# A change to a kernel

A Trainium2 kernel in raw Bass. Each change is traced through the code before it is run; then its result is given, and at the end why.

## The inputs

From the reference program:

~~~python
kernel_name = 'mk_flamingo_gated_d4_seqx_r8_579d6e'
~~~

The reference program's inputs, by name, type and shape:

~~~text
x: float32 [4, 256, 128]
ctx_1024: float32 [4, 64, 128]
mask_Bx1x1xS2_ff0: float32 [4, 1, 1, 64]
mask_SxS_bc0: bool [256, 256]
g_xattn: float32 [4]
g_ffn: float32 [4]
L0_xattn_query_kernel: float32 [16, 128, 64]
L0_xattn_key_kernel: float32 [16, 128, 64]
L0_xattn_value_kernel: float32 [16, 128, 64]
L0_xattn_projection_kernel: float32 [16, 64, 128]
L0_xattn_projection_bias: float32 [128]
L0_ffn_W1: float32 [512, 128]
L0_ffn_b1: float32 [512]
L0_ffn_W2: float32 [128, 512]
L0_ffn_b2: float32 [128]
L0_ffn_scale: float32 []
L1_xattn_WQ: float32 [128, 1024]
L1_xattn_bQ: float32 [1024]
L1_xattn_WK: float32 [128, 1024]
L1_xattn_bK: float32 [1024]
L1_xattn_WV: float32 [128, 1024]
L1_xattn_bV: float32 [1024]
L1_xattn_WO: float32 [1024, 128]
L1_xattn_bO: float32 [128]
L1_ffn_expert_tokens: float32 [8, 128]
L1_ffn_W1: float32 [8, 128, 512]
L1_ffn_b1: float32 [8, 512]
L1_ffn_W2: float32 [8, 512, 512]
L1_ffn_b2: float32 [8, 512]
L1_ffn_W3: float32 [8, 512, 128]
L1_ffn_b3: float32 [8, 128]
L2_xattn_Wq: float32 [128, 128]
L2_xattn_bq: float32 [128]
L2_xattn_Wk: float32 [128, 128]
L2_xattn_bk: float32 [128]
L2_xattn_Wv: float32 [128, 128]
L2_xattn_bv: float32 [128]
L2_ffn_gate_w: float32 [8, 128]
L2_ffn_gate_up_proj: float32 [8, 1024, 128]
L2_ffn_down_proj: float32 [8, 128, 512]
L3_xattn_Wq: float32 [128, 128]
L3_xattn_Wk: float32 [128, 128]
L3_xattn_Wv: float32 [128, 128]
L3_xattn_hist_W: float32 [128, 256]
L3_xattn_hist_b: float32 [256]
L3_xattn_hist_ln_g: float32 [256]
L3_xattn_hist_ln_b: float32 [256]
L3_xattn_ctx_W1: float32 [256, 64]
L3_xattn_ctx_b1: float32 [64]
L3_xattn_ctx_W2: float32 [64, 1]
L3_xattn_ctx_b2: float32 [1]
L3_xattn_kg_W1: float32 [256, 128]
L3_xattn_kg_b1: float32 [128]
L3_xattn_kg_ln_g: float32 [128]
L3_xattn_kg_ln_b: float32 [128]
L3_xattn_kg_W2: float32 [128, 144]
L3_xattn_kg_b2: float32 [144]
L3_xattn_proj_W: float32 [128, 128]
L3_xattn_proj_b: float32 [128]
L3_ffn_router_w: float32 [8, 128]
L3_ffn_gate_w: float32 [8, 128, 256]
L3_ffn_up_w: float32 [8, 128, 256]
L3_ffn_down_w: float32 [8, 256, 128]
~~~

## The kernel

This version passes the check below. Parts that the changes do not touch are left out, as marked.

~~~python
import numpy as np
import concourse.bass as bass
from concourse import mybir
from contextlib import ExitStack, nullcontext
F32 = mybir.dt.float32
BF16 = mybir.dt.bfloat16
I32 = mybir.dt.int32
U32 = mybir.dt.uint32
U8 = mybir.dt.uint8
ALU = mybir.AluOpType
ACT = mybir.ActivationFunctionType
AX = mybir.AxisListType.X
# ... lines 13 to 15 left out
NT = T // P
C = 64
EPS = 1e-5
class Tally:
    def __init__(self, sem):
        self.sem, self.n, self.top, self.mark = sem, 0, None, 0
    def add(self, instruction, by=1):
        instruction.then_inc(self.sem, by)
        self.n += by
        return instruction
# ... lines 26 to 32 left out
    def wait(self, engine):
        engine.wait_ge(self.sem, self.now())
class Together:
    current = None
    def __init__(self, nc):
        self.nc, self.scopes, self.block = nc, [], nc.Block()
    def __enter__(self):
        Together.current = self
        self.opened = self.block.__enter__()
        return self.opened
    def __exit__(self, *error):
        Together.current = None
        self.block.__exit__(*error)
        for scope in reversed(self.scopes):
            scope.free()
class Scope:
    def __init__(self, nc, name):
        self.nc, self.name, self.stack, self.sems = nc, name, ExitStack(), []
    def __enter__(self):
        self.stack.__enter__()
        if Together.current:
            Together.current.scopes.append(self)
        return self
    def __exit__(self, *error):
        if not Together.current:
# ... lines 58 to 76 left out
    def block(self):
        return nullcontext(Together.current.opened) if Together.current else self.nc.Block()
def row(ap):
    return ap.rearrange("(a n) -> a n", a=1)
def setup(nc, a, keep, heads0):
    with Scope(nc, "setup") as s:
        gates_raw = s.sb("gates_raw", [P, 2 * B])
        ctx = s.sb("ctx", [P, 2, D])
        ps = s.psum("ps", [P, 2, 512])
        ctx_loaded, gates_loaded = s.sem("ctx_loaded"), s.sem("gates_loaded")
        zeroed, identity_made, ctx_turned = s.sem("zeroed"), s.sem("identity_made"), s.sem("ctx_turned")
        ctx_kept, gates_made, half_made = s.sem("ctx_kept"), s.sem("gates_made"), s.sem("half_made")
        with s.block() as block:
            @block.sync
            def _(sp):
                sp.dma_start(ctx[:], a["ctx_1024"].rearrange("(u b) k d -> (b k) u d", u=2)).then_inc(ctx_loaded, 16)
                sp.dma_start(gates_raw[:, 0:B], row(a["g_xattn"]).to_broadcast([P, B])).then_inc(gates_loaded, 16)
                sp.dma_start(gates_raw[:, B:2 * B], row(a["g_ffn"]).to_broadcast([P, B])).then_inc(gates_loaded, 16)
                sp.dma_start(keep.x[:], a["x"].rearrange("b (u p) d -> p (b u) d", p=P)).then_inc(keep.x_loaded, 16)
                heads0.load(sp)
            @block.gpsimd
            def _(pool):
                pool.iota(keep.iota[:], pattern=[[1, P]], base=0, channel_multiplier=0,
                          allow_small_or_imprecise_dtypes=True)
                pool.iota(keep.iota_tiles[:], pattern=[[P, NT]], base=0, channel_multiplier=0,
                          allow_small_or_imprecise_dtypes=True)
                pool.iota(keep.token[:], pattern=[[P, NT]], base=0, channel_multiplier=1,
                          allow_small_or_imprecise_dtypes=True)
                pool.memset(keep.identity[:], 0.0).then_inc(zeroed, 1)
                pool.memset(keep.neg_half[:], -0.5).then_inc(half_made, 1)
                pool.wait_ge(zeroed, 1)
                pool.affine_select(out=keep.identity[:], in_=keep.identity[:], compare_op=ALU.not_equal, fill=1.0,
                                   base=0, pattern=[[-1, P]], channel_multiplier=1).then_inc(identity_made, 1)
            @block.scalar
            def _(act):
                act.wait_ge(gates_loaded, 32)
                act.activation(keep.gates[:], gates_raw[:], ACT.Tanh).then_inc(gates_made, 1)
            @block.tensor
            def _(pe):
                pe.wait_ge(ctx_loaded, 16)
                pe.wait_ge(identity_made, 1)
                for u in range(2):
                    pe.transpose(ps[:, u, 0:P], ctx[:, u, :], keep.identity[:]).then_inc(ctx_turned, 1)
            @block.vector
            def _(dve):
                for u in range(2):
                    dve.wait_ge(ctx_turned, u + 1)
                    dve.tensor_copy(keep.ctx_t[:, u * P:(u + 1) * P], ps[:, u, 0:P]).then_inc(ctx_kept, 1)
class RowStats:
    def __init__(self, keep, s):
        self.keep = keep
        self.stats, self.moments = s.sb("stats", [P, NT, 6]), s.sb("moments", [P, NT, 2])
        self.var_eps, self.rstd = s.sb("var_eps", [P, NT]), s.sb("rstd", [P, NT])
        self.stats_made, self.moments_made = s.sem("stats_made"), s.sem("moments_made")
        self.var_ready, self.rstd_ready = s.sem("var_ready"), s.sem("rstd_ready")
# ... lines 132 to 138 stand in the diff
        dve.wait_ge(self.moments_made, NT)
        dve.tensor_scalar(self.var_eps[:], self.moments[:, :, 1], EPS, None, ALU.add).then_inc(self.var_ready, 1)
    def gpsimd(self, pool):
        pool.wait_ge(self.var_ready, 1)
        pool.tensor_tensor(self.rstd[:], self.var_eps[:], self.keep.neg_half[:, 0:NT], ALU.pow)\
            .then_inc(self.rstd_ready, 1)
class HeadWeights:
    def __init__(self, s, weights, biases, out_bias):
        self.weights, self.biases, self.out_bias = weights, biases, out_bias
        self.wq, self.wk, self.wv = (s.sb(n, [P, 16 * C]) for n in ("wq", "wk", "wv"))
        self.wo = s.sb("wo", [P, 8, D])
        self.bias_rows = s.sb("bias_rows", [24, P])
        self.out_bias_rows = s.sb("out_bias_rows", [P, D])
        self.loaded, self.bias_loaded = s.sem("loaded"), s.sem("bias_loaded")
        self.out_bias_loaded, self.wo_loaded = s.sem("out_bias_loaded"), s.sem("wo_loaded")
    def load(self, sp):
        for to, w in zip((self.wq, self.wk, self.wv), self.weights[:3]):
            if len(w.shape) == 3:
                sp.dma_start(to[:].rearrange("i (h o) -> i h o", o=C), w.rearrange("h i o -> i h o"))\
# ... lines 158 to 166 left out
        sp.dma_start(self.out_bias_rows[:], row(self.out_bias).to_broadcast([P, D])).then_inc(self.out_bias_loaded, 16)
def head_operands(nc, keep, name, w, scale, scores_rhs, values_rhs, score_bias, load_ahead=None):
    pairs = 8
    with Scope(nc, name) as s:
        wq, wk, wv, wo, bias_rows, biases = w.wq, w.wk, w.wv, w.wo, w.bias_rows, w.biases
# ... lines 172 to 182 left out
        with s.block() as block:
            @block.sync
            def _(sp):
# ... lines 186 to 188 left out
                if load_ahead:
                    load_ahead(sp)
# ... lines 191 to 194 left out
            def _(pe):
                def project(p):
# ... lines 197 to 201 left out
                    pe.transpose(ps[:, 2 + u, 0:P], wq[:, cols], keep.identity[:]).then_inc(sem["wq_turned"], 1)
# ... lines 203 to 205 left out
                def fold(p):
# ... lines 207 to 213 left out
                    for e in range(2):
                        rows = slice(e * C, (e + 1) * C)
                        mm = pe.matmul(ps[:, 4 + e, 0:256], wq_t[rows, u, :], k_t[rows, u, :], start=True, stop=True)
                        if biases:
                            mm = pe.matmul(ps[:, 4 + e, 256:512], bias[rows, p:p + 1].to_broadcast([C, P]),
                                           k_t[rows, u, :], start=True, stop=True)
# ... lines 220 to 261 left out
            def _(dve):
# ... lines 263 to 266 left out
                def keep_kv(p):
                    u = p % 2
                    dve.wait_ge(sem["kv_made"], p + 1)
                    if p >= 2:
                        dve.wait_ge(sem["scores_made"], 2 * (p - 1))
                    bk = bias[:, pairs + p:pairs + p + 1] if biases else 0.0
                    dve.tensor_scalar(k_t[:, u, :], ps[:, u, 0:256], bk, None, ALU.add).then_inc(sem["k_kept"], 1)
                    if p >= 2:
                        dve.wait_ge(sem["values_made"], p - 1)
                    for e in range(2):
                        rows = slice(e * C, (e + 1) * C)
                        bv = bias[rows, 2 * pairs + p:2 * pairs + p + 1] if biases else 0.0
                        dve.tensor_scalar(v_diag[rows, u, :, e, :],
                                          ps[rows, u, 256:512].rearrange("r (b k) -> r b k", b=B), bv, None, ALU.add)\
                            .then_inc(sem["v_kept"], 1)
                dve.wait_ge(sem["diag_zeroed"], 1)
                keep_kv(0)
                for p in range(pairs):
                    if p + 1 < pairs:
                        keep_kv(p + 1)
                    dve.wait_ge(sem["values_made"], p + 1)
# ... lines 288 to 294 stand in the diff
    with Scope(nc, name) as s:
        moments, rstd = rows.moments, rows.rstd
        xn = s.sb("xn", [P, 2, D])
        xn_t = s.sb("xn_t", [P, 2, P])
        q_t = s.sb("q_t", [P, 2, P]) if query else xn_t
        e = s.sb("e", [P, 2, heads, C])
        probs_t = s.sb("probs_t", [P, 2, pairs, P])
        top = s.sb("top", [P, 2, heads])
        total = s.sb("total", [P, 2, heads])
        inverse = s.sb("inverse", [P, 2, heads])
        change = s.sb("change", [P, 2, D])
        ps_scores = s.psum("ps_scores", [P, 2, heads, C])
        ps_turned = s.psum("ps_turned", [P, 2, 4, P])
        ps_out = s.psum("ps_out", [P, 512])
        ps_xn = s.psum("ps_xn", [P, 512])
        names = ["xn_ready", "xn_turned",
                 "xn_kept", "q_made", "q_kept", "scores_made", "top_found", "biased", "centred", "exp_done", "total_made",
                 "inverse_made", "probs_ready", "probs_turned", "probs_kept", "out_made", "change_made", "x_done"]
        sem = {n: s.sem(n) for n in names}
        with s.block() as block:
            @block.gpsimd
            def _(pool):
                def normalise(t, u):
                    pool.wait_ge(sem["inverse_made"], t + 1)
                    pool.tensor_tensor(e[:, u], e[:, u], inverse[:, u, :, None].to_broadcast([P, heads, C]), ALU.mult)\
                        .then_inc(sem["probs_ready"], 1)
                if not own_columns:
# ... lines 322 to 327 stand in the diff
                    pe.wait_ge(sem["xn_ready"], t + 1)
                    if not first:
                        pe.wait_ge(sem["xn_kept"], t)
                    if query and not first:
                        pe.wait_ge(sem["q_kept"], t)
                    pe.transpose(ps_xn[:, 0:P], xn[:, u, :], keep.identity[:]).then_inc(sem["xn_turned"], 1)
                def queries(t, u):
                    if query:
                        pe.wait_ge(sem["xn_kept"], t + 1)
                        pe.matmul(ps_xn[:, P:2 * P], query[0], xn_t[:, u, :], start=True, stop=True)\
                            .then_inc(sem["q_made"], 1)
                def scores(t, u, b, first=False):
                    pe.wait_ge(sem["q_kept" if query else "xn_kept"], t + 1)
                    if not first:
                        pe.wait_ge(sem["centred"], t - 1)
                    for half in range(2):
                        mm = pe.matmul(ps_scores[:, u, 8 * half:8 * half + 8, :].rearrange("p h k -> p (h k)"),
                                       q_t[:, u, :], scores_rhs[:, b, 512 * half:512 * half + 512],
                                       start=True, stop=True)
                    mm.then_inc(sem["scores_made"], 1)
# ... lines 348 to 388 left out
            def _(act):
# ... lines 390 to 394 left out
                def keep_q(t, u, first=False):
                    if query:
# ... lines 397 to 399 left out
                        act.activation(q_t[:, u, :], ps_xn[:, P:2 * P], ACT.Identity, bias=query[1],
                                       scale=query_scale)\
# ... lines 402 to 433 left out
            def _(dve):
                dve.wait_ge(rows.rstd_ready, 1)
# ... lines 436 to 466 left out
                def update(t, u):
# ... lines 468 to 485 left out
                    dve.scalar_tensor_tensor(out=xt, in0=change[:, u, :], scalar=gate, in1=xt, op0=ALU.mult,
# ... lines 487 to 506 left out
EXPERTS, CHOSEN = 8, 2
TILES = CHOSEN * NT + EXPERTS - 1
SLOTS = TILES * P
class Routes:
    def __init__(self, nc, s, name, before=0):
        self.before, self.gathers_before = before, [16 * before * len(range(u, TILES, 4)) for u in range(4)]
        self.weight = s.sb(f"{name}_weight", [P, CHOSEN, NT])
        self.slot = s.sb(f"{name}_slot", [P, CHOSEN, NT], U32)
# ... lines 515 to 518 left out
def route(nc, keep, name, routes, router, gate, weighted):
    with Scope(nc, name) as s:
# ... lines 521 to 524 left out
        best_at, best_f = s.sb("best_at", [P, NT, 8], U32), s.sb("best_f", [P, CHOSEN, NT])
        chosen, any_chosen = s.sb("chosen", [P, CHOSEN, NT, EXPERTS]), s.sb("any_chosen", [P, NT, EXPERTS])
        before = s.sb("before", [P, P])
# ... lines 528 to 534 left out
        picked, slot_f = s.sb("picked", [P, CHOSEN, NT, EXPERTS]), s.sb("slot_f", [P, CHOSEN, NT])
        slot_i = s.sb("slot_i", [P, 3, CHOSEN * NT], I32)
        place_f = s.sb("place_f", [P, 2, CHOSEN * NT])
        at_row = s.sb("at_row", [P, CHOSEN * NT, P], mybir.dt.float16)
        is_tile = s.sb("is_tile", [P, CHOSEN * NT, TILES])
        at_tile = s.sb("at_tile", [P, CHOSEN * NT, TILES], mybir.dt.float16)
# ... lines 541 to 547 left out
        with s.block() as block:
# ... lines 549 to 556 left out
            def _(pool):
# ... lines 558 to 563 left out
                pool.affine_select(out=before[:], in_=ones[:], compare_op=ALU.is_gt, fill=0.0, base=0,
                                   pattern=[[1, P]], channel_multiplier=-1).then_inc(sem["cut"], 1)
            @block.tensor
            def _(pe):
# ... lines 568 to 581 left out
                pe.matmul(ps[:, 4, 0:NT * EXPERTS], before[:], flat, start=True, stop=True)
# ... lines 583 to 585 left out
                for n in range(CHOSEN * NT):
                    mm = pe.matmul(ps[:, 5, 0:TILES], at_row[:, n, :], at_tile[:, n, :], start=(n == 0),
                                   stop=(n == CHOSEN * NT - 1))
# ... lines 589 to 598 left out
            def _(dve):
# ... lines 600 to 614 left out
                then(dve.tensor_copy(best_f[:], best_at[:, :, 0:CHOSEN].rearrange("p t k -> p k t")))
                for k in range(CHOSEN):
# ... lines 617 to 620 left out
                if weighted:
# ... lines 622 to 624 left out
                    then(dve.tensor_scalar(routes.weight[:, 0, :], gap[:], gate, None, ALU.mult))
                    steps.add(dve.tensor_tensor(routes.weight[:, 1, :], grown[:], routes.weight[:, 0, :], ALU.mult))
                else:
                    steps.add(dve.tensor_scalar(routes.weight[:], keep.neg_half[:, 0:CHOSEN * NT].rearrange(
                        "p (k t) -> p k t", k=CHOSEN), gate, -1.0, ALU.mult, ALU.mult))
# ... lines 630 to 650 left out
                for k in range(CHOSEN):
# ... lines 652 to 660 left out
                n = CHOSEN * NT
# ... lines 662 to 665 left out
                for k in range(CHOSEN):
# ... lines 667 to 681 left out
def pairs_of_tiles(engine, first, last, step):
    pairs = (last - first + 1) // 2
    with engine.Fori(0, pairs) as i:
# ... lines 685 to 688 left out
def expert_index(engine, routes, j):
    return engine.value_load(routes.expert_of[0:1, bass.ds(j, 1)], min_val=0, max_val=EXPERTS - 1)
# ... lines 691 to 1014 left out
                        j = 1 + 2 * i + u
                        keep_slots(j + 2, 1 - u)
                        multiply(j + 1, u)
                        keep_result(j - 1, u, i, first)
                steady(0, True)
                with dve.Fori(1, (TILES - 3) // 2) as i:
                    steady(i, False)
                j = TILES - 2
                multiply(j + 1, 0)
                keep_result(j - 1, 0, (j - 1) // 2)
                keep_result(j, 1, j // 2)
                keep_result(j + 1, 0, (j + 1) // 2)
class Combine:
    def __init__(self, keep, s, routes, out=None):
        self.keep, self.routes, self.out = keep, routes, out
        self.mine = s.sb("mine", [P, CHOSEN, NT, D])
        self.added, self.stored = s.sem("added"), s.sem("stored")
    def gather(self, pool):
        for t in range(NT):
            for k in range(CHOSEN):
# ... lines 1035 to 1045 stand in the diff
                for k in range(CHOSEN):
                    dve.wait_ge(self.keep.got[CHOSEN * t + k], 16 * (routes.before + 1))
                    if k:
                        dve.wait_ge(self.added, CHOSEN * t + k)
# ... lines 1050 to 1055 stand in the diff
                for b in range(B):
                    sp.wait_ge(self.added, 2 * CHOSEN * (b + 1))
                    sp.dma_start(self.out[b].rearrange("(u p) d -> p u d", p=P), x[:, 2 * b:2 * b + 2, :])\
                        .then_inc(self.stored, 16)
                sp.wait_ge(self.stored, 16 * B)
def turn_gated_weights(nc, a, keep, name, gate_up, down, w_in, w_out):
    width = down.shape[2]
    jobs = []
    for e in range(EXPERTS):
        for n in range(2 * width // 512):
            jobs.append((gate_up[:, e, 4 * n:4 * n + 4, :], w_in[:, e, 512 * n:512 * n + 512]))
        jobs.append((down[:, e, :].rearrange("o (c k) -> o c k", k=P), w_out[:, e, :, :].rearrange("k c o -> k (c o)")))
    with Scope(nc, name) as s:
        ps = s.psum("ps", [P, 2, 512])
        turned, kept = s.sem("turned"), s.sem("kept")
        with s.block() as block:
            @block.tensor
            def _(pe):
                for e, n in enumerate(keep.raw_loaded):
                    pe.wait_ge(n, 16)
# ... lines 1076 to 1087 left out
class ConvWeights:
# ... lines 1089 to 1097 left out
    def load(self, a, sp):
        def rows_of(v, rows, n):
            return row(a[v]).to_broadcast([rows, n])
# ... lines 1101 to 1113 left out
def conv_kernels(nc, keep, name, w, taps, gather):
    heads, wide, inner = 16, 2 * D, 64
    with Scope(nc, name) as s:
# ... lines 1117 to 1119 left out
        stats, moments, rstd = s.sb("stats", [P, 2, 6]), s.sb("moments", [P, 2, 2]), s.sb("rstd", [P, 2, 1])
# ... lines 1121 to 1136 left out
        with s.block() as block:
            @block.gpsimd
            def _(pool):
# ... lines 1140 to 1148 left out
                gather(pool)
# ... lines 1150 to 1214 left out
            def _(dve):
# ... lines 1216 to 1222 left out
                for u in range(2):
                    steps.add(dve.bn_stats(stats[:, u, :], eh[:, u, :]))
                steps.wait(dve)
                for u in range(2):
                    steps.add(dve.bn_aggr(moments[:, u, :], stats[:, u, :]))
# ... lines 1228 to 1260 left out
                then(dve.bn_stats(kp_stats[:], kp[:]))
# ... lines 1262 to 1285 left out
def conv_attention_any_mask(nc, a, keep, name, taps, gate):
    heads, wide = 16, 8
    scale = float(wide) ** -0.5
    with Scope(nc, name) as s:
        ps = s.psum("ps", [P, 8, 512])
        norm = Normed(s, keep, ps[:, 0], ps[:, 1])
        wq, wk, wv, proj = (s.sb(n, [P, D]) for n in ("wq", "wk", "wv", "proj"))
# ... lines 1293 to 1309 left out
        with s.block() as block:
            @block.sync
            def _(sp):
                with sp.If(keep.mask_is_odd(sp) > 0):
                    for to, w in zip((wq, wk, wv, proj), ("Wq", "Wk", "Wv", "proj_W")):
# ... lines 1315 to 1342 left out
            def _(pe):
                with pe.If(keep.mask_is_odd(pe) > 0):
# ... lines 1345 to 1349 left out
                    with pe.Fori(0, B) as b:
                        xt = norm.xt[:, bass.ds(2 * b, 2), :].rearrange("p t k -> p (t k)")
                        pe.wait_ge(sem["x_done"], b + 1)
                        pe.matmul(ps[:, 2, 0:S], wq[:], xt, start=True, stop=True)
# ... lines 1354 to 1411 left out
            def _(dve):
                with dve.If(keep.mask_is_odd(dve) > 0):
# ... lines 1414 to 1425 left out
                    with dve.Fori(0, B) as b:
# ... lines 1427 to 1481 left out
                        dve.scalar_tensor_tensor(out=xb, in0=change[:], scalar=gate, in1=xb, op0=ALU.mult, op1=ALU.add)\
                            .then_inc(sem["x_done"], 1)
def check_mask(nc, a, keep, name):
    with Scope(nc, name) as s:
        mask_u8, given, causal = s.sb("mask_u8", [P, 2, S], U8), s.sb("given", [P, 2, S]), s.sb("causal", [P, 2, S])
        ones, off = s.sb("ones", [P, 1]), s.sb("off", [P, 1])
        ps = s.psum("ps", [1, 1])
        names = ["loaded", "ones_set", "causal_set", "causal_made", "steps", "off_ready", "off_counted", "flagged"]
        sem = {n: s.sem(n) for n in names}
        with s.block() as block:
            @block.sync
            def _(sp):
                sp.dma_start(mask_u8[:], a["mask_SxS_bc0"].rearrange("(u i) j -> i u j", i=P)).then_inc(sem["loaded"], 16)
            @block.gpsimd
            def _(pool):
                pool.memset(ones[:], 1.0).then_inc(sem["ones_set"], 1)
                pool.memset(causal[:], 1.0).then_inc(sem["causal_set"], 1)
                pool.wait_ge(sem["causal_set"], 1)
                pool.affine_select(out=causal[:], in_=causal[:], compare_op=ALU.is_ge, fill=0.0, base=-1,
                                   pattern=[[-P, 2], [1, S]], channel_multiplier=-1).then_inc(sem["causal_made"], 1)
            @block.tensor
            def _(pe):
                pe.wait_ge(sem["ones_set"], 1)
                pe.wait_ge(sem["off_ready"], 1)
                pe.matmul(ps[:], off[:], ones[:], start=True, stop=True).then_inc(sem["off_counted"], 1)
            @block.vector
            def _(dve):
                steps = Tally(sem["steps"])
                dve.wait_ge(sem["loaded"], 16)
                steps.add(dve.tensor_copy(given[:], mask_u8[:]))
                steps.wait(dve)
                dve.wait_ge(sem["causal_made"], 1)
                steps.add(dve.tensor_tensor(given[:], given[:], causal[:], ALU.not_equal))
                steps.wait(dve)
                dve.tensor_reduce(off[:], given[:].rearrange("p u j -> p (u j)"), AX, ALU.max)\
                    .then_inc(sem["off_ready"], 1)
                dve.wait_ge(sem["off_counted"], 1)
                dve.tensor_scalar(keep.odd_mask[:], ps[:], 1.0, None, ALU.min).then_inc(sem["flagged"], 1)
                dve.wait_ge(sem["flagged"], 1)
def conv_attention_causal(nc, a, keep, name, taps, gate):
# ... lines 1522 to 1527 left out
    with Scope(nc, name) as s:
# ... lines 1529 to 1531 left out
        wq, wk, wv, proj, bias = (s.sb(n, [P, D]) for n in ("wq", "wk", "wv", "proj", "bias"))
# ... lines 1533 to 1560 left out
        jobs = ([("keys", 0, g, "dve_read") for g in range(G)] + [("queries", 0, g, "act_read") for g in range(G)]
                + [("q_f", half, 0, "act_read") for half in range(2)] + [("k_f", half, 0, "dve_read") for half in range(2)]
                + [("v", half, before, "act_read") for before in range(2) for half in range(2)]
# ... lines 1564 to 1574 left out
        def spread_keys(engine, steps, ready, b):
            if b >= 2:
                engine.wait_ge(sem["scores_made"], G * 3 * (b - 1))
            if b >= 2:
                engine.wait_ge(ready, G * (b - 1))
            for c in range(3):
                tap = row_taps[:, b * G:(b + 1) * G, c:c + 1].to_broadcast([rows3, G, S])
                to = one_shift if c else keys_summed
                steps.add(engine.tensor_tensor(to[:], keys[:, :, b, c:c + S], tap, ALU.mult))
                steps.wait(engine)
                if c:
                    steps.add(engine.tensor_tensor(keys_summed[:], keys_summed[:], one_shift[:], ALU.add))
                    steps.wait(engine)
            for g in range(G):
                engine.tensor_tensor(keys_apart[:, b % 2, g], keys_summed[:, g:g + 1].to_broadcast([rows3, R, S]),
# ... lines 1590 to 1592 left out
        with s.block() as block:
            @block.sync
            def _(sp):
                with sp.If(keep.mask_is_odd(sp) < 1):
                    for to, w in zip((wq, wk, wv, proj), ("Wq", "Wk", "Wv", "proj_W")):
# ... lines 1598 to 1601 left out
            def _(pool):
                with pool.If(keep.mask_is_odd(pool) < 1):
# ... lines 1604 to 1651 left out
                    def near_values(b, t):
# ... lines 1653 to 1659 left out
                        for below_by, rows in enumerate((v, v_before)):
                            near_steps.add(pool.tensor_tensor(
                                near_v[:, n % 4, below_by], rows[:, n],
# ... lines 1663 to 1697 left out
            def _(pe):
                with pe.If(keep.mask_is_odd(pe) < 1):
# ... lines 1700 to 1704 left out
                    for n, (what, half, which, _) in enumerate(jobs):
# ... lines 1706 to 1713 left out
                        elif what in ("q_f", "k_f"):
                            mm = pe.matmul(bank(n), (wq if what == "q_f" else wk)[:], of_batches, start=True, stop=True)
# ... lines 1716 to 1802 left out
            def _(act):
                with act.If(keep.mask_is_odd(act) < 1):
# ... lines 1805 to 1824 left out
                    def misc(use):
# ... lines 1826 to 1835 left out
                        else:
                            act.activation(change[:, 2 * b:2 * b + 2].rearrange("p t k -> p (t k)"), ps[:, 6, 0:2 * D],
                                           ACT.Copy, scale=gate).then_inc(sem["misc_read"], 1)
# ... lines 1839 to 1871 left out
            def _(dve):
                with dve.If(keep.mask_is_odd(dve) < 1):
                    norm.vector(dve)
                    dve.wait_ge(sem["loaded"], 80)
                    for n, w in enumerate((wq, wk)):
# ... lines 1877 to 1956 left out
                    def gather(n):
# ... lines 1958 to 1980 left out
                    for n in range(len(units)):
                        if n + 1 < len(units):
                            centre(n + 1)
                        if n == 0:
                            dve.wait_ge(norm.xn_ready, NT)
                            dve.scalar_tensor_tensor(out=keep.x[:], in0=bias[:, None, :].to_broadcast([P, NT, D]),
                                                     scalar=gate, in1=keep.x[:], op0=ALU.mult, op1=ALU.add)\
                                .then_inc(sem["biased_x"], 1)
                        gather(n)
# ... lines 1990 to 1992 left out
                            normalise(n)
                        if n % 3 == 1 and n // 3 + 2 < B:
                            products_of(n // 3 + 2)
                    normalise(len(units) - 1)
class Keep:
    def __init__(self, nc, s):
        self.x = s.sb("x", [P, NT, D])
        self.ctx_t = s.sb("ctx_t", [P, B * C])
        self.identity = s.sb("identity", [P, P])
        self.gates = s.sb("gates", [P, 2 * B])
        self.neg_half = s.sb("neg_half", [P, 16])
        self.iota = s.sb("iota", [P, P])
        self.iota_tiles = s.sb("iota_tiles", [P, NT])
        self.token = s.sb("token", [P, NT])
        self.odd_mask = s.sb("odd_mask", [1, 1], I32)
        self.x_loaded = s.sem("x_loaded")
        self.routes = [Routes(nc, s, f"ffn{n + 1}", n) for n in range(3)]
        self.gathered = [s.gpsimd_dma_sem(f"gathered{u}") for u in range(4)]
        self.got = [s.gpsimd_dma_sem(f"got{k}{t}") for t in range(NT) for k in range(CHOSEN)]
# ... lines 2012 to 2018 stand in the diff
        wk, wv = s.sb("wk", [P, D]), s.sb("wv", [P, D])
        ctx_twice = s.sb("ctx_twice", [P, B, 2, C])
        bias_k, head_mask, k_t = s.sb("bias_k", [P, 1]), s.sb("head_mask", [P, heads]), s.sb("k_t", [P, B * C])
        ps = s.psum("ps", [P, 2, 512])
        names = ["weights_loaded", "bias_loaded", "mask_loaded", "ones_set", "lower_cut", "mask_made", "k_made",
                 "k_kept", "v_made", "rhs_zeroed", "v_kept", "k_spread", "ones_placed", "q_scaled", "ctx_doubled",
                 "out_bias_loaded"]
        sem = {n: s.sem(n) for n in names}
        with s.block() as block:
            @block.sync
            def _(sp):
                sp.dma_start(wk[:], a["L2_xattn_Wk"]).then_inc(sem["weights_loaded"], 16)
                sp.dma_start(wv[:], a["L2_xattn_Wv"]).then_inc(sem["weights_loaded"], 16)
                sp.dma_start(wq[:], a["L2_xattn_Wq"]).then_inc(sem["weights_loaded"], 16)
                sp.dma_start(score_bias[:].rearrange("p b k -> p (b k)"),
                             a["mask_Bx1x1xS2_ff0"].rearrange("b x y k -> (x y) (b k)").to_broadcast([P, B * C]))\
                    .then_inc(sem["mask_loaded"], 16)
                sp.wait_ge(sem["mask_loaded"], 16)
                for to, v in ((bias_k, "L2_xattn_bk"), (bias_q, "L2_xattn_bq")):
                    sp.dma_start(to[:], a[v].rearrange("(p c) -> p c", c=1)).then_inc(sem["bias_loaded"], 16)
                sp.dma_start(out_bias_rows[:], row(a["L2_xattn_bv"]).to_broadcast([P, D]))\
# ... lines 2040 to 2046 stand in the diff
                pool.memset(values_rhs[:], 0.0).then_inc(sem["rhs_zeroed"], 1)
                pool.wait_ge(sem["ones_set"], 1)
                pool.affine_select(out=head_mask[:], in_=head_mask[:], compare_op=ALU.is_ge, fill=0.0, base=0,
                                   pattern=[[-wide, heads]], channel_multiplier=1).then_inc(sem["lower_cut"], 1)
                pool.wait_ge(sem["lower_cut"], 1)
                pool.affine_select(out=head_mask[:], in_=head_mask[:], compare_op=ALU.is_ge, fill=0.0, base=wide - 1,
                                   pattern=[[wide, heads]], channel_multiplier=-1).then_inc(sem["mask_made"], 1)
                pool.wait_ge(sem["rhs_zeroed"], 1)
                pool.wait_ge(sem["mask_made"], 1)
                for e in range(2):
                    if e:
                        pool.wait_ge(sem["ones_placed"], e)
                    pool.memset(values_rhs[e * C:(e + 1) * C, :, :, 2 * wide + e:2 * wide + e + 1], 1.0)\
                        .then_inc(sem["ones_placed"], 1)
                pool.wait_ge(sem["ones_placed"], 2)
                gather(pool)
            @block.tensor
            def _(pe):
                pe.wait_ge(sem["weights_loaded"], 48)
# ... lines 2066 to 2072 left out
            def _(act):
                act.wait_ge(sem["bias_loaded"], 32)
                act.activation(bias_q[:], bias_q[:], ACT.Copy, scale=scale).then_inc(sem["q_scaled"], 1)
                act.wait_ge(sem["v_made"], 1)
                act.wait_ge(sem["rhs_zeroed"], 1)
                for e in range(2):
                    rows = slice(e * C, (e + 1) * C)
                    act.activation(values_rhs[rows, :, :, e * wide:(e + 1) * wide],
                                   ps[rows, 1, :].rearrange("r (b p e d) -> r b p e d", b=B, e=2, d=wide)[:, :, :, e, :],
# ... lines 2082 to 2096 left out
class Normed:
    def __init__(self, s, keep, bank_a, bank_b, padded=False):
        self.keep, self.banks, self.padded = keep, (bank_a, bank_b), padded
        self.xn, self.xt = s.sb("xn", [P, NT, D]), s.sb("xt", [P, B, S + 2] if padded else [P, NT, P])
        self.stats, self.moments = s.sb("stats", [P, NT, 6]), s.sb("moments", [P, NT, 2])
        self.var_eps, self.rstd = s.sb("var_eps", [P, NT]), s.sb("rstd", [P, NT])
        self.stats_made, self.moments_made = s.sem("stats_made"), s.sem("moments_made")
        self.var_ready, self.rstd_ready = s.sem("var_ready"), s.sem("rstd_ready")
        self.xn_ready, self.xn_turned, self.xt_ready = s.sem("xn_ready"), s.sem("xn_turned"), s.sem("xt_ready")
    def vector(self, dve):
        x = self.keep.x
        for t in range(NT):
            dve.bn_stats(self.stats[:, t, :], x[:, t, :]).then_inc(self.stats_made, 1)
        for t in range(NT):
            dve.wait_ge(self.stats_made, t + 1)
            dve.bn_aggr(self.moments[:, t, :], self.stats[:, t, :]).then_inc(self.moments_made, 1)
        dve.wait_ge(self.moments_made, NT)
        dve.tensor_scalar(self.var_eps[:], self.moments[:, :, 1], EPS, None, ALU.add).then_inc(self.var_ready, 1)
        dve.wait_ge(self.rstd_ready, 1)
        for t in range(NT):
            dve.tensor_scalar(self.xn[:, t, :], x[:, t, :], self.moments[:, t, 0:1], self.rstd[:, t:t + 1],
                              ALU.subtract, ALU.mult).then_inc(self.xn_ready, 1)
    def gpsimd(self, pool):
        pool.wait_ge(self.var_ready, 1)
        pool.tensor_tensor(self.rstd[:], self.var_eps[:], self.keep.neg_half[:, 0:NT], ALU.pow)\
            .then_inc(self.rstd_ready, 1)
# ... lines 2123 to 2138 left out
def lora_ffn(nc, a, keep, name, gate):
    with Scope(nc, name) as s:
# ... lines 2141 to 2151 left out
        with s.block() as block:
# ... lines 2153 to 2222 left out
            def _(dve):
# ... lines 2224 to 2248 left out
                def update(b):
# ... lines 2250 to 2253 left out
                    dve.scalar_tensor_tensor(out=keep.x[:, 2 * b:2 * b + 2, :], in0=change[:, b % 2], scalar=gate,
# ... lines 2255 to 2281 left out
            def _(pe):
                pe.wait_ge(w.loaded, 96)
                pe.transpose(ps[:, 0:64], w.b_rows[:], keep.identity[0:64, 0:64]).then_inc(turned, 1)
            @block.vector
            def _(dve):
                dve.wait_ge(turned, 1)
                dve.tensor_copy(w.b[:], ps[:, 0:64]).then_inc(kept, 1)
def program(nc, a, out):
    with Scope(nc, "keep") as s:
        keep = Keep(nc, s)
        def gate(kind, layer):
            return keep.gates[:, B * kind + layer:B * kind + layer + 1]
        with Scope(nc, "experts1") as own:
            w = GeluWeights(own)
            with Scope(nc, "heads1") as early:
                heads1 = HeadWeights(early, [a[f"L1_xattn_{n}"] for n in ("WQ", "WK", "WV", "WO")],
                                     [a[f"L1_xattn_{n}"] for n in ("bQ", "bK", "bV")], a["L1_xattn_bO"])
                def load_layer1(sp):
                    heads1.load(sp)
                    load_gelu_weights(a, w, sp)
# ... lines 2302 to 2308 stand in the diff
                        block.vector(rows.vector)
                        head_operands(nc, keep, "operands0", heads0, 0.125, scores_rhs, values_rhs, None, load_layer1)
                        block.gpsimd(rows.gpsimd)
                    cross_attention(nc, a, keep, "core0", scores_rhs, values_rhs, None, heads0.out_bias_rows, gate(0, 0),
                                    rows)
                lora_ffn(nc, a, keep, "ffn0", gate(1, 0))
                with Scope(nc, "attention1") as q:
                    scores_rhs, values_rhs = q.sb("scores_rhs", [P, B, 16 * C]), q.sb("values_rhs", [P, B, 8, D])
                    score_bias = q.sb("score_bias", [P, B, 16 * C])
                    rows = RowStats(keep, q)
                    with Together(nc) as block:
                        block.vector(rows.vector)
                        head_operands(nc, keep, "operands1", heads1, 0.125, scores_rhs, values_rhs, score_bias)
                        block.gpsimd(rows.gpsimd)
                    cross_attention(nc, a, keep, "core1", scores_rhs, values_rhs, score_bias, heads1.out_bias_rows,
                                    gate(0, 1), rows)
            turn_expert_biases(nc, keep, "biases1", w)
            route(nc, keep, "route1", keep.routes[0], a["L1_ffn_expert_tokens"], gate(1, 1), False)
            gelu_experts(nc, keep, "experts1", keep.routes[0], w.w1, w.w2, w.w3, w.b[:, 0:32], w.b[:, 32:64], w.b3)
        with Scope(nc, "experts23") as own:
# ... lines 2329 to 2331 left out
            with Scope(nc, "kernels") as conv:
                conv_weights = ConvWeights(conv)
                with Scope(nc, "experts2") as experts2:
                    w_in2, w_out2 = experts2.sb("w_in2", [P, EXPERTS, 1024]), experts2.sb("w_out2", [P, EXPERTS, 4, D])
                    with Scope(nc, "raw2") as raw:
                        gate_up, down = raw.sb("gate_up", [P, EXPERTS, 8, D]), raw.sb("down", [P, EXPERTS, 512])
                        keep.raw_loaded = [raw.sem("gate_up_loaded"), raw.sem("down_loaded")]
                        def load_layers23(sp):
                            sp.dma_start(gate_up[:], a["L2_ffn_gate_up_proj"].rearrange("e (c i) h -> i e c h", i=P))\
                                .then_inc(keep.raw_loaded[0], 16)
                            sp.dma_start(down[:], a["L2_ffn_down_proj"].rearrange("e h i -> h e i"))\
                                .then_inc(keep.raw_loaded[1], 16)
                            conv_weights.load(a, sp)
                            for n, v in enumerate(("gate", "up")):
                                sp.dma_start(w_in3[:, :, 256 * n:256 * (n + 1)], a[f"L3_ffn_{v}_w"].rearrange("e d i -> d e i"))\
                                    .then_inc(loaded3, 16)
                            sp.dma_start(w_out3[:], a["L3_ffn_down_w"].rearrange("e (c i) d -> i e c d", i=P))\
                                .then_inc(loaded3, 16)
                        with Scope(nc, "attention2") as q:
                            scores_rhs, values_rhs = q.sb("scores_rhs", [P, B, 16 * C]), q.sb("values_rhs", [P, B, 8, 18])
                            score_bias, wq = q.sb("score_bias", [P, B, C]), q.sb("wq", [P, D])
                            bias_q, out_bias = q.sb("bias_q", [P, 1]), q.sb("out_bias", [P, D])
# ... lines 2354 to 2373 stand in the diff
                    gated_experts(nc, keep, "gated2", keep.routes[1], w_in2, w_out2)
                with Together(nc) as block, Scope(nc, "combine2") as c:
                    combine = Combine(keep, c, keep.routes[1])
                    conv_kernels(nc, keep, "kernels3", conv_weights, taps, combine.gather)
                    combine.add(block)
            conv_attention_any_mask(nc, a, keep, "masked3", taps, gate(0, 3))
            conv_attention_causal(nc, a, keep, "causal3", taps, gate(0, 3))
            with nc.Block() as block:
                @block.tensor
                def _(pe):
                    pe.wait_ge(loaded3, 48)
            route(nc, keep, "route3", keep.routes[2], a["L3_ffn_router_w"], gate(1, 3), True)
            gated_experts(nc, keep, "gated3", keep.routes[2], w_in3, w_out3)
        with Together(nc) as block, Scope(nc, "combine3") as c:
            combine = Combine(keep, c, keep.routes[2], out)
            block.gpsimd(combine.gather)
            combine.add(block)
def kernel(**inputs):
    import concourse.bacc as bacc
    from concourse.bass_utils import run_bass_kernel_spmd
# ... lines 2394 to 2404 left out
~~~

## The check

Each version is built for the chip and then run in the instruction-level simulator with its race detector on. The run must end, and the outputs must be finite and agree with the reference within bounds. A version can fail by a data race, a semaphore race, a deadlock, NaN or inf, wrong values, a read of memory that it has not written, or a refusal by the build. The simulator fills memory that was never written with NaN and refuses most reads of bytes that still belong to an earlier tile.

## Change 1, to the kernel above

~~~diff
--- before.py
+++ after.py
@@ -132,7 +132,11 @@
     def vector(self, dve):
         dve.wait_ge(self.keep.x_loaded, 16)
         for t in range(NT):
-            dve.bn_stats(self.stats[:, t, :], self.keep.x[:, t, :]).then_inc(self.stats_made, 1)
+            self.stats_of_tile(dve, t)
+        self.join_stats(dve)
+    def stats_of_tile(self, dve, t):
+        dve.bn_stats(self.stats[:, t, :], self.keep.x[:, t, :]).then_inc(self.stats_made, 1)
+    def join_stats(self, dve):
         for t in range(NT):
             dve.wait_ge(self.stats_made, t + 1)
             dve.bn_aggr(self.moments[:, t, :], self.stats[:, t, :]).then_inc(self.moments_made, 1)
@@ -288,7 +292,7 @@
                     dve.tensor_copy(values_rhs[:, :, p, :], ps[:, 6 + p % 2, :].rearrange("r (b n) -> r b n", b=B))\
                         .then_inc(sem["values_kept"], 1)
 def cross_attention(nc, a, keep, name, scores_rhs, values_rhs, score_bias, out_bias_rows, gate, rows, query=None,
-                    query_scale=1.0):
+                    query_scale=1.0, load_ahead=None):
     heads, pairs = 16, 8
     width = values_rhs.shape[3]
     own_columns = width < D
@@ -322,6 +326,8 @@
                     with pool.Fori(0, NT // 2) as i:
                         for u in range(2):
                             normalise(2 * i + u, u)
+            if load_ahead:
+                block.sync(load_ahead)
             @block.tensor
             def _(pe):
                 def turn_xn(t, u, first=False):
@@ -1035,11 +1041,11 @@
                 pool.indirect_dma_start(self.mine[:, k, t, :], None, self.routes.results,
                                         bass.IndirectOffsetOnAxis(ap=self.routes.slot[:, k, t:t + 1], axis=0))\
                     .then_inc(self.keep.got[CHOSEN * t + k], 16)
-    def wait_gathered(self, engine):
-        for got in self.keep.got:
-            engine.wait_ge(got, 16 * (self.routes.before + 1))
-    def add(self, block):
+    def add(self, block, rows=None):
         x, routes = self.keep.x, self.routes
+        def stats(dve, t):
+            dve.wait_ge(self.added, CHOSEN * (t + 1))
+            rows.stats_of_tile(dve, t)
         @block.vector
         def _(dve):
             for t in range(NT):
@@ -1050,6 +1056,13 @@
                     dve.scalar_tensor_tensor(out=x[:, t, :], in0=self.mine[:, k, t, :],
                                              scalar=routes.weight[:, k, t:t + 1], in1=x[:, t, :],
                                              op0=ALU.mult, op1=ALU.add).then_inc(self.added, 1)
+                if rows and t:
+                    stats(dve, t - 1)
+            if rows:
+                stats(dve, NT - 1)
+                rows.join_stats(dve)
+        if rows:
+            block.gpsimd(rows.gpsimd)
         if self.out is not None:
             @block.sync
             def _(sp):
@@ -2012,7 +2025,7 @@
     def mask_is_odd(self, engine):
         return engine.value_load(self.odd_mask[0:1, 0:1], min_val=0, max_val=1)
 def latent_operands(nc, a, keep, name, scores_rhs, values_rhs, score_bias, wq, bias_q, scale, out_bias_rows,
-                    gather, load_ahead):
+                    gather):
     heads = 16
     wide = D // heads
     with Scope(nc, name) as s:
@@ -2040,7 +2053,6 @@
                     .then_inc(sem["out_bias_loaded"], 16)
                 sp.wait_ge(sem["out_bias_loaded"], 16)
                 sp.wait_ge(sem["weights_loaded"], 48)
-                load_ahead(sp)
             @block.gpsimd
             def _(pool):
                 pool.memset(head_mask[:], 1.0).then_inc(sem["ones_set"], 1)
@@ -2302,7 +2314,9 @@
                 with Scope(nc, "attention0") as q:
                     heads0 = HeadWeights(q, [a[f"L0_xattn_{n}_kernel"] for n in ("query", "key", "value", "projection")],
                                          None, a["L0_xattn_projection_bias"])
-                    setup(nc, a, keep, heads0)
+                    with Together(nc):
+                        check_mask(nc, a, keep, "mask")
+                        setup(nc, a, keep, heads0)
                     scores_rhs, values_rhs = q.sb("scores_rhs", [P, B, 16 * C]), q.sb("values_rhs", [P, B, 8, D])
                     rows = RowStats(keep, q)
                     with Together(nc) as block:
@@ -2354,20 +2368,11 @@
                             rows = RowStats(keep, q)
                             with Together(nc) as block, Scope(nc, "combine1") as c:
                                 combine = Combine(keep, c, keep.routes[0])
-                                def load_then(sp):
-                                    combine.wait_gathered(sp)
-                                    load_layers23(sp)
-                                check_mask(nc, a, keep, "mask")
                                 latent_operands(nc, a, keep, "operands2", scores_rhs, values_rhs, score_bias, wq, bias_q,
-                                                8 ** -0.5, out_bias, combine.gather, load_then)
-                                def rows_of_sum(dve):
-                                    dve.wait_ge(combine.added, CHOSEN * NT)
-                                    rows.vector(dve)
-                                combine.add(block)
-                                block.vector(rows_of_sum)
-                                block.gpsimd(rows.gpsimd)
+                                                8 ** -0.5, out_bias, combine.gather)
+                                combine.add(block, rows)
                             cross_attention(nc, a, keep, "core2", scores_rhs, values_rhs, score_bias, out_bias,
-                                            gate(0, 2), rows, (wq[:], bias_q[:]), 8 ** -0.5)
+                                            gate(0, 2), rows, (wq[:], bias_q[:]), 8 ** -0.5, load_layers23)
                         with Together(nc):
                             turn_gated_weights(nc, a, keep, "weights2", gate_up, down, w_in2, w_out2)
                             route(nc, keep, "route2", keep.routes[1], a["L2_ffn_gate_w"], gate(1, 2), True)
~~~

### Trace

1. The hunks, in order.
- `RowStats.vector` is split into `stats_of_tile` and `join_stats`: `stats`, `moments`, `stats_made`, `moments_made`; the tail with `var_ready` now belongs to `join_stats`.
- `cross_attention` gains `load_ahead=None`.
- `block.sync(load_ahead)` is added to the block of `cross_attention`.
- `wait_gathered` is removed (waits on `keep.got`); `add` gains `rows` and a helper `stats` that waits on `added`.
- The VectorE loop of `add` interleaves `bn_stats` on `keep.x`, then `join_stats`, then `block.gpsimd(rows.gpsimd)`.
- `latent_operands` loses `load_ahead` and its call (two hunks).
- `check_mask` and `setup` now share one `Together` block: `keep.odd_mask`, two PSUM tensors named `ps`, the `mask` buffers and semaphores.
- `combine1` loses `check_mask`, `load_then` and `rows_of_sum`; `load_layers23` goes to `core2`.

2. Constants. `Tally.now` and lines 13 to 15 are left out. The setup load `"b (u p) d -> p (b u) d"` with `x[:, 2 * b:2 * b + 2, :]` gives two tiles per batch. `ps[:, 6 + p % 2, :]` split by `b=B` over 512 columns and `ctx_t` of `B * C` filled by two copies of P columns give B = 4, so NT = 8, CHOSEN * NT = 16.

3. Does the split change layers 0 and 1? `vector` waits on `x_loaded` 16, issues 8 `bn_stats`, then calls `join_stats`, whose body is the old second loop plus `dve.wait_ge(self.moments_made, NT)` and the `var_eps` line. The instruction stream is identical.

4. The VectorE loop of `add` with `rows`. Does a `bn_stats` read a tile of `x` whose update is still in flight? The Trainium skill, "VectorE: DVE Perf Modes", warns that a same-engine read after a write needs a semaphore.
- t = 0: k = 0 raises `added` to 1; k = 1 waits `added >= 1`, raises it to 2. No stats.
- t = 1: updates raise it to 3 and 4; `stats(dve, 0)` waits `added >= 2`, reads `x[:, 0, :]`.
- t = 4: `added` goes to 9 and 10; `stats(dve, 3)` waits 8, reads `x[:, 3, :]`.
- t = 7: 15 and 16; `stats(dve, 6)` waits 14. After the loop `stats(dve, 7)` waits 16.
Only VectorE increments `added`, in queue order, so value 2(t+1) belongs to the second update of tile t. The neighbour behind the `bn_stats` of tiles 0 to 5 is the update of tile t+2, other bytes of `x`. `dve.wait_ge(self.added, CHOSEN * (t + 1))` closes it.

5. `stats_made` counts tiles 0 to 7 in order, 8 increments, and `join_stats` waits 1 to 8; `moments_made` reaches 8 = NT. The dropped wait `x_loaded >= 16` was met in the first `Together` block of layer 0. `if rows and t` works on a plain object, and `combine2` and `combine3` pass no `rows`, so they emit what they did.

6. Can GpSimd deadlock in `combine1`? Its queue holds the `latent_operands` part ending in `gather(pool)`, then `rows.gpsimd`, which waits `var_ready >= 1`. VectorE raises `var_ready` after the adds, which need `got`, raised by gathers issued earlier on that queue. No cycle forms. `core2` still waits `rows.rstd_ready`, raised once.

7. Waits that leave with the removed code. `wait_gathered` held the SP loads until the 16 gathers were done. The gathers write `mine` and read `routes.results`; the loads write `gate_up`, `down`, the `ConvWeights` buffers, `w_in3`, `w_out3`, allocated in the enclosing scopes and live together with `mine`, so they share no bytes. Every `got` semaphore is still waited to `16 * (routes.before + 1)` by VectorE in `add`. The removed `added >= 16` is replaced by `stats(dve, NT - 1)`. The SP part of `latent_operands` still ends on `out_bias_loaded` and `weights_loaded`.

8. `load_layers23` in `core2`. Its DMAs may outlive the block, since SP waits for none of them. Do they land on bytes `core2` uses or frees? Their targets belong to `raw2`, `kernels` and `experts23`, all outside `core2` and `attention2`, and so do the semaphores `raw_loaded` and `loaded3`. The reader of `gate_up` and `down` is guarded by `for e, n in enumerate(keep.raw_loaded): pe.wait_ge(n, 16)`, each semaphore raised by one DMA. `loaded3` gets 3 × 16 = 48, matched by `pe.wait_ge(loaded3, 48)`. The waits for `conv_weights` are left out. Whether `cross_attention` has another SP body is also in left-out lines; the printed `names` hold no DMA semaphore, and several bodies per engine in one block already occur under `Together`.

9. `check_mask` with `setup` in one block: space and banks. `Scope.__exit__` under `Together` defers freeing to `scope.free()` after the block, so both scopes are live. PSUM holds the mask `ps` of `[1, 1]` and the setup `ps` of `[P, 2, 512]`, which is 4096 bytes per partition. Could the setup tensor start 4 bytes into bank 0 and share it? The transposes write 128 columns of row u, which fit a bank either way. For a collision, the mask matmul and its VectorE read must overlap the setup accesses.
- TensorE order: mask matmul (`off_counted`), then the two transposes.
- VectorE order: `dve.wait_ge(sem["off_counted"], 1)`, read of mask `ps`, then copies after `ctx_turned`.
- The one unordered pair that could share bank 0 is transpose u = 0 against the VectorE read of mask `ps`. The Trainium skill, "PSUM — Partial Sum Buffer", states that two engines on one bank and quadrant collide. The placement is decided by `Scope.psum` and the allocator, which are left out. The printed lines give two separate live tensors with no common bytes and no fault. Transposes u = 0 and u = 1 of setup stay 2048 bytes apart, in different banks from one another.

10. Cycles in that block. SP issues the mask load, then the setup loads. GpSimd makes `ones`, `causal`, then the identity, waiting only on its own semaphores. VectorE needs `loaded`, `causal_made`, `off_counted`; TensorE needs `ones_set`, `off_ready`, then `ctx_loaded`, `identity_made`. `off_ready` precedes the wait on `off_counted`, so the chain runs forward. Added SBUF is 512 + 2048 + 2048 bytes and two scalars with S = 256, beside `ctx` at 1 KiB, before `scores_rhs` (16 KiB) and `values_rhs` (16 KiB) are allocated, so it sits below the later peak.

11. Who writes `odd_mask` before its read? `dve.tensor_scalar(keep.odd_mask[:], ps[:], 1.0, None, ALU.min)` followed by the wait on `flagged`, now in the first block. The buffer lives in `keep`; the printed readers are `masked3` and `causal3`, many blocks later. `check_mask` reads only the input mask and its own buffers, nothing that `setup` makes.

12. Weighing. No certain fault was found. Counts and values are unchanged. The riskiest new access in the printed lines is `bn_stats` on `x[:, t, :]` inside the add loop, closed by `dve.wait_ge(self.added, CHOSEN * (t + 1))`; the late loads of `gate_up`, `down`, `w_in3` and `w_out3` are closed by the waits on `raw_loaded` and `loaded3`. The remaining possible fault is a bank shared by the two `ps` tensors in step 9, which the printed lines do not show. The version is expected to pass.

Verdict before the run: it passes the check (chance of passing: 80 in 100).

### Result

The version passed the check.

## Why change 1 passed

A near version read memory that it had not written, or went out of bounds:

~~~text
RuntimeError: Attempt to read data for sbuf tensor keep_odd_mask (id: 14) accessed memory that's uninitialized
~~~

From that version to this one:

~~~diff
--- before.py
+++ after.py
@@ -1042,7 +1042,4 @@
                                         bass.IndirectOffsetOnAxis(ap=self.routes.slot[:, k, t:t + 1], axis=0))\
                     .then_inc(self.keep.got[CHOSEN * t + k], 16)
-    def wait_gathered(self, engine):
-        for got in self.keep.got:
-            engine.wait_ge(got, 16 * (self.routes.before + 1))
     def add(self, block, rows=None):
         x, routes = self.keep.x, self.routes
@@ -2318,5 +2315,7 @@
                     heads0 = HeadWeights(q, [a[f"L0_xattn_{n}_kernel"] for n in ("query", "key", "value", "projection")],
                                          None, a["L0_xattn_projection_bias"])
-                    setup(nc, a, keep, heads0)
+                    with Together(nc):
+                        check_mask(nc, a, keep, "mask")
+                        setup(nc, a, keep, heads0)
                     scores_rhs, values_rhs = q.sb("scores_rhs", [P, B, 16 * C]), q.sb("values_rhs", [P, B, 8, D])
                     rows = RowStats(keep, q)
~~~

The change deletes `check_mask(nc, a, keep, "mask")` from the `combine1` block, and the easiest break was to lose the call altogether. The rule comes from the code and the message: a buffer needs a writer before its first read. The one printed writer of `keep.odd_mask` is `dve.tensor_scalar(keep.odd_mask[:], ps[:], 1.0, None, ALU.min)` in `check_mask`; `mask_is_odd` reads it with `value_load` in `conv_attention_any_mask` and `conv_attention_causal`.

The near version had plain `setup(nc, a, keep, heads0)` and stopped on `keep_odd_mask` "accessed memory that's uninitialized". This version adds `with Together(nc):` around `check_mask` and `setup`, so the flag is written, and `flagged` is waited, in the first block. The message names the tensor and not the reader; the first is likely a `mask_is_odd` load in `masked3`. On a chip the engines would likely branch on leftover SBUF bytes (not run).

The interleaved `bn_stats` are held by `dve.wait_ge(self.added, CHOSEN * (t + 1))`, with values 2 to 16 for tiles 0 to 7. The readers of the late loads are held by the waits on `raw_loaded` (16 each) and `loaded3` (48); the waits for the `conv_weights` loads are not printed. The pass does not show how the two `ps` tensors behave on the chip.

The trace in hindsight. Step 11 decided it, naming the writer of `odd_mask` ahead of its readers; step 4 closed the `added` waits with correct counts. One statement is false: "first `Together` block of layer 0" in step 5 is wrong for the wait on `x_loaded`: after the change the first `Together` block is `check_mask` with `setup`, and the wait stands in the second. Steps 2, 8 and 9 rested on left-out lines: the constants, the `conv_weights` waits, a possible other SP body, and `Scope.psum`. The run reported no race, so for the check it settles the bank doubt of step 9 and the doubts of step 8.

To carry over. When a change moves a call out of one block, find where it lands again and check that every buffer it alone writes, such as `keep.odd_mask`, still has its writer ahead of the first read.
